# A change to a kernel

A Trainium2 kernel in raw Bass. Each change is traced through the code before it is run; then its result is given, and at the end why.

## The inputs

The reference program's inputs, by name, type and shape:

~~~text
L0_attn_x: float32 [8, 256, 128]
L0_attn_w_qkv: float32 [384, 128]
L0_attn_w_out: float32 [128, 128]
L0_ffn_w_gate_w: float32 [128, 8]
L0_ffn_w_gate_b: float32 [8]
L0_ffn_W1: float32 [8, 128, 32]
L0_ffn_b1: float32 [8, 32]
L0_ffn_W2: float32 [8, 32, 128]
L0_ffn_b2: float32 [8, 128]
L1_attn_w_kv_down: float32 [128, 128]
L1_attn_w_kv_up: float32 [128, 2048]
L1_attn_w_q: float32 [128, 1024]
L1_attn_w_out: float32 [1024, 128]
L1_ffn_w_in: float32 [512, 128]
L1_ffn_w_out: float32 [128, 256]
L1_ffn_w1: float32 [512, 128]
L1_ffn_w2: float32 [8, 128, 256]
L1_ffn_wg: float32 [2, 128]
L1_ffn_we: float32 [8, 128]
L1_ffn_gb: float32 [2]
L1_ffn_eb: float32 [8]
~~~

## The kernel

This version passes the check below. Parts that the changes do not touch are left out, as marked.

~~~python
from contextlib import ExitStack
import concourse.bass as bass
from concourse import mybir
F32 = mybir.dt.float32
F32R = mybir.dt.float32r
BF16 = mybir.dt.bfloat16
ALU = mybir.AluOpType
ACT = mybir.ActivationFunctionType
AX_X = mybir.AxisListType.X
B, S, D = 8, 256, 128
C = S // 128
NT = B * C
LH, LD = 16, 8
E = 8
SUB = 32
K_TOP = S // 2
NH, HD = 16, 64
NP = NH // 2
HID = 256
# ... lines 20 to 30 stand in the diff
        def sem(name):
            return ctx.enter_context(nc.semaphore(name))
        X = sb("X", [128, NT, D])
        wqkv = sb("wqkv", [128, 3 * D])
        wo0 = sb("wo0", [128, D])
        wg0 = sb("wg0", [128, E])
        bg0 = sb("bg0", [128, E])
        w1a = sb("w1a", [128, 2, 128])
# ... lines 39 to 85 stand in the diff
        gm = sb("gm", [128, NT, 1])
        gs = sb("gs", [128, NT, 1])
# ... lines 88 to 96 left out
        x2_hi, x2_lo = sb("x2_hi", [128, B, S], F32R), sb("x2_lo", [128, B, S], F32R)
# ... lines 98 to 115 left out
        acc4 = sums[:, :, 0:512].rearrange("p c (e d) -> p c e d", e=4)
        acc2 = sums[:, :, 512:768].rearrange("p c (e d) -> p c e d", e=2)
# ... lines 118 to 126 stand in the diff
            a_o a_ot a_to a_x a_ls a_v a_vs a3_va a3_rs a3_vec a3_xn a3_xT a3_hi a3_xs a3_lo a3_lg a3_lgs
# ... lines 128 to 131 left out
        def wait_apart(eng, *waits):
            values = []
            for _, value in waits:
                if not isinstance(value, int):
                    own = eng.alloc_register(f"apart{len(apart_regs)}")
                    apart_regs.append(own)
# ... lines 138 to 144 stand in the diff
            count = [0]
            def link(ins, start=None, apart=False):
                count[0] += 1
                ins.then_inc(s[name], 1)
                value = (0 if start is None else start) + base + count[0]
                if apart:
                    wait_apart(eng, (name, value))
# ... lines 152 to 171 stand in the diff
            return min(n, most) if isinstance(n, int) else n
        def mm3(pe, dst, w, m, start=True, stop=True, skip=False):
# ... lines 174 to 202 stand in the diff
            with sp.Fori(0, B) as b:
                sp.wait_ge(s["f_y"], b + 1)
                sp.dma_start(out[:, b, :, :], X[:, :, :].rearrange("p (b c) d -> p b c d", c=C)[:, b, :, :]).then_inc(s["out_done"], 16)
            sp.wait_ge(s["out_done"], 16 * B)
        Xb = X[:, :, :].rearrange("p (b c) d -> p b c d", c=C)
        gcb = gc[:, :, :].rearrange("p (b c) e -> p b c e", c=C)
# ... lines 209 to 237 stand in the diff
                pool.wait_ge(s["s3_o"], b + 1)
                root("s3", b + 1)
            pool.wait_ge(s["s3_h"], B)
            pool.memset(v65[:, :, :, :, HD:HD + 1], 1.0).then_inc(s["ones"], 1)
            def causal_zeros(k, p, b):
# ... lines 243 to 249 left out
            def next_latents(k, p, b):
# ... lines 251 to 253 left out
            def root3(k, p, b):
                if p == NP - 1:
# ... lines 256 to 262 stand in the diff
                    pool.wait_ge(s["f_pr"], 2 * n + 2)
                    pool.tensor_tensor(acc4[:, c], prod[:, c, 0:4, :], prod[:, c, 4:8, :], ALU.add).then_inc(s["f_ad"], 1)
                    pool.wait_ge(s["f_ad"], 2 * n + 1)
                    pool.tensor_tensor(acc2[:, c], acc4[:, c, 0:2, :], acc4[:, c, 2:4, :], ALU.add).then_inc(s["f_ad"], 1)
                    pool.wait_ge(s["f_ad"], 2 * n + 2)
# ... lines 268 to 288 stand in the diff
            with act.Fori(0, B) as b:
# ... lines 290 to 294 left out
                act.copy(x2_hi[:, b, :], PS[:, 3, 0:S]).then_inc(s["s3_hi"], 1)
                act.wait_ge(s["s3_lat"], b + 1)
                act.copy(lat_hi[:, b, :], PS[:, 4, 0:S]).then_inc(s["s3_lhi"], 1)
            act.wait_ge(s["ones"], 2)
            def high_parts(k, p, b):
# ... lines 300 to 302 left out
                for h in range(2):
                    for half in range(2):
                        last = act.activation(qq2[64 * half:64 * half + 64, p % 4, h, :], PS[64 * h:64 * h + 64, 0, 0:S], ACT.Copy,
                                              scale=float(HD) ** -0.5)
# ... lines 307 to 309 left out
            def maxima(k, p, b):
# ... lines 311 to 315 left out
            def exps(k, p, b):
# ... lines 317 to 327 left out
            def next_values(k, p, b):
                if not (isinstance(b, int) and b + 1 >= B):
                    keep_values(b + 1, p)
            def turned3(k, p, b):
                if p == NP - 1:
# ... lines 333 to 335 left out
                    act.copy(xT[:], PS[:, 6, 0:S]).then_inc(s["a3_xs"], 1)
                    act.copy(x3_hi[:, b, :], PS[:, 6, 0:S]).then_inc(s["a3_hi"], 1)
            def logits3(k, p, b):
                if p == NP - 1:
                    act.wait_ge(s["a3_lg"], b + 1)
                    lg = PS[:, 6, 0:C * 10].rearrange("p (c e) -> p c e", c=C)
                    act.copy(gateb[:, b, :, :], lg[:, :, 2:10])
# ... lines 343 to 349 stand in the diff
            act.activation(gd[:], ga[:], ACT.Exp).then_inc(s["s5g_e2"], 1)
            def gated(b, par):
# ... lines 352 to 354 left out
                act.activation(th, PS[:, 0:2, :].rearrange("p n (m t) -> p (n m) t", m=2), ACT.Tanh, scale=0.5).then_inc(s["f_th"], 1)
# ... lines 356 to 358 left out
                act.copy(hT_hi[:, par], hg).then_inc(s["f_ghi"], 1)
            gated(0, 0)
            gated(1, 1)
            with act.Fori(1, B // 2) as i:
                gated(2 * i, 0)
# ... lines 364 to 371 stand in the diff
                link(last, start, apart=True)
# ... lines 373 to 379 stand in the diff
                    last = v.tensor_scalar(xn[:, c, :], Xb[:, b, c, :], mv[:, c, 0:1], rstd[:, c:c + 1],
                                           ALU.subtract, ALU.mult)
                return last
# ... lines 383 to 419 stand in the diff
            wideE = [128, NT, E]
# ... lines 421 to 431 left out
            v.tensor_tensor(ga[:], gate[:], over(gm), ALU.subtract).then_inc(s["s2_d"], 1)
# ... lines 433 to 455 left out
            with v.Fori(0, B) as b:
                link, count = chain(v, "s3_vec")
                st = b * V3
# ... lines 459 to 477 left out
            def row_max(k, p, b):
# ... lines 479 to 483 left out
            def normalise(k, p, b):
# ... lines 485 to 492 left out
            def turned_y(k, p, b):
# ... lines 494 to 499 left out
                v.tensor_tensor(y_lo[:], ps, y_hi[:].bitcast(F32), ALU.subtract).then_inc(s["a_ylo"], 1)
            def output(k, p, b):
                if p == NP - 1:
                    v.wait_ge(s["a_o"], k + 1)
                    v.tensor_copy(oT[:], PS[:, 7, 0:S]).then_inc(s["a_ot"], 1)
            def residual(k, p, b):
                if p == NP - 1:
                    v.wait_ge(s["a_to"], b + 1)
                    v.tensor_tensor(Xb[:, b, :, :], Xb[:, b, :, :], PS[:, 7, S:2 * S].rearrange("p (c d) -> p c d", c=C), ALU.add).then_inc(s["a_x"], 1)
            def norm3(k, p, b):
                if p == NP - 1:
                    link, count = chain(v, "a3_vec")
                    wait_apart(v, ("a_x", b + 1))
                    moments(b, link, b * 2, "a3")
            def apply3(k, p, b):
                if p == NP - 1:
                    normalised(b, "a3", b + 1).then_inc(s["a3_xn"], 1)
            def low3(k, p, b):
# ... lines 518 to 524 stand in the diff
            link(v.tensor_tensor(gate[:], gate[:], bg1[:, None, 2:10].broadcast_to(wideE), ALU.add))
            link(v.tensor_reduce(gm[:], gc[:, :, 0:2], AX_X, ALU.max))
            link(v.memset(ga[:], 0.0))
            v.tensor_tensor(ga[:, :, 0:2], gc[:, :, 0:2], gm[:].broadcast_to([128, NT, 2]), ALU.subtract).then_inc(s["s5g_d"], 1)
# ... lines 529 to 575 left out
            def final(b):
# ... lines 577 to 580 left out
                v.tensor_tensor(Xb[:, b, :, :], Xb[:, b, :, :], acc1, ALU.add).then_inc(s["f_y"], 1)
            def ffn(b, par, more=True):
# ... lines 583 to 594 left out
            with v.Fori(0, B // 2 - 1) as i:
                ffn(2 * i + 1, 1)
                ffn(2 * i + 2, 0)
# ... lines 598 to 662 stand in the diff
                    last = pe.matmul(PS[:, 0, S * half:S * half + S], w1a[:, half, :], x1T[:, b, :], start=True, stop=True)
# ... lines 664 to 675 left out
                pe.wait_ge(s["s3_xn"], b + 1)
# ... lines 677 to 683 stand in the diff
                    pe.wait_ge(s["a_exp"], k - 1)
# ... lines 685 to 690 left out
            def turn_y(k, p, b):
                pe.wait_ge(s["a_yn"], k + 1)
                pe.wait_ge(s["a_vs"], upto(k + 5 + NV, B * NV))
# ... lines 694 to 701 left out
            def project(k, p, b):
# ... lines 703 to 707 left out
            def attend(k, p, b):
# ... lines 709 to 712 left out
                for c in range(C):
                    for h in range(2):
                        dst = PS[:, 5, 65 * (2 * c + h):65 * (2 * c + h) + 65]
# ... lines 716 to 719 left out
            def scores(k, p, b):
# ... lines 721 to 723 left out
                for h in range(2):
                    for c in range(C):
# ... lines 726 to 728 left out
                        last = pe.matmul(PS[:, 1 + h, 256 * c:256 * c + 128], identb[:], maskneg[:], start=False, stop=True,
                                         skip_group_check=True)
                last.then_inc(s["a_s"], 1)
            def values(b, g, *read):
                pe.wait_ge(s["a_ls"], b + 1)
                if read:
                    pe.wait_ge(s[read[0]], read[1])
                t, w = slice(128 * (g % 2), 128 * (g % 2) + 128), slice(S * (g // 2), S * (g // 2) + S)
                mm3(pe, PS[:, 6, 0:S], (ls_hi[:, t], ls_lo[:, t]), (wv_hi[:, w], wv_lo[:, w])).then_inc(s["a_v"], 1)
            def next_values(k, p, b, early=True):
                if early == (p > 0) and not (isinstance(b, int) and b + 1 >= B):
                    values(b + 1, p, *(("a_ylo", k - 4) if from_(k, 5) else ("a_vs", NV + k)))
            def first_values(k, p, b):
                next_values(k, p, b, early=False)
            def scores_t(k, p, b):
# ... lines 744 to 746 left out
                for h in range(2):
                    pe.matmul(PS[:, 3 + h, 0:384], sel2r[:, h, :], negc[:, p % 2, :], start=True, stop=False, skip_group_check=True)
                    for c in range(C):
                        t, kt = slice(128 * c, S), slice(128 * c, 128 * c + 128)
                        dst = PS[:, 3 + h, 256 * c:256 + 128 * c]
# ... lines 752 to 754 left out
            def add_output(k, p, b):
# ... lines 756 to 761 left out
            def turn_output(k, p, b):
                if p == NP - 1:
                    pe.wait_ge(s["a_ot"], b + 1)
                    for c in range(C):
                        last = pe.transpose(PS[:, 7, S + 128 * c:S + 128 * c + 128], oT[:, 128 * c:128 * c + 128], ident[:])
                    last.then_inc(s["a_to"], 1)
            def turn3(k, p, b):
                if p == NP - 1:
                    pe.wait_ge(s["a3_xn"], b + 1)
                    pe.wait_ge(s["a_vs"], upto(k + 10 + NV, B * NV))
                    pe.wait_ge(s["a_ylo"], upto(k + 5, NK))
                    transposes(6, xn, "a3_xT")
            def logits3(k, p, b):
                if p == NP - 1:
                    pe.wait_ge(s["a3_xs"], b + 1)
                    pe.wait_ge(s["a_vs"], upto(k + 11 + NV, B * NV))
                    pe.wait_ge(s["a3_lo"], b + 1)
                    pe.wait_ge(s["a_ylo"], upto(k + 6, NK))
                    for c in range(C):
                        last = pe.matmul(PS[:, 6, 10 * c:10 * c + 10], xT[:, 128 * c:128 * c + 128], wg1[:], start=True, stop=True)
# ... lines 782 to 789 stand in the diff
                if from_(b, 1):
# ... lines 791 to 823 left out
            with pe.Fori(0, B // 2 - 1) as i:
                hidden(2 * i + 2, 0)
                outputs(2 * i + 1, 1)
# ... lines 827 to 835 stand in the diff
    import concourse.bacc as _bacc
    from concourse.bass_utils import run_bass_kernel_spmd as _run
    i = {k: np.asarray(a) for k, a in inputs.items()}
    HDIM = NH * HD
    p = np.arange(128)
    j = np.arange(128)
    a = {
        "x": i["L0_attn_x"].reshape(NT, 128, D).transpose(1, 0, 2),
        "wqkv0": i["L0_attn_w_qkv"].T, "wout0": i["L0_attn_w_out"].T,
        "wgate0": i["L0_ffn_w_gate_w"], "bgate0": np.broadcast_to(i["L0_ffn_w_gate_b"], (128, E)),
        "w1_0": i["L0_ffn_W1"].reshape(2, 4, D, SUB).transpose(2, 0, 1, 3).reshape(128, 2, 128),
# ... lines 847 to 867 stand in the diff
    }
# ... lines 869 to 878 left out
~~~

## The check

Each version is built for the chip and then run in the instruction-level simulator with its race detector on. The run must end, and the outputs must be finite and agree with the reference within bounds. A version can fail by a data race, a semaphore race, a deadlock, NaN or inf, wrong values, a read of memory that it has not written, or a refusal by the build. The simulator fills memory that was never written with NaN and refuses most reads of bytes that still belong to an earlier tile.

## Change 1, to the kernel above

~~~diff
--- before.py
+++ after.py
@@ -20,11 +20,13 @@
 LN_EPS = 1e-5
 EPS = 1e-6
 NV = 4 * C
+KV = LH * (LD + 1) * LD
+CUTS = dict(down=128, kup=NH * HD, vup=NH * HD, q=NH * HD, out=NP * D, hid=1024, exp=2048, ffn=256)
+CHUNK = sum(CUTS.values()) // NT
 NK = B * NP
 LAST_LAG = 10
-def build(nc, x_in, wqkv0, wout0, wgate0, bgate0, w1_0, b1_0, w2_0, b2_0, wdown, wkup, wvup, wq1, wout1,
-          win1, w1_1, wff1, wexp1, wgate1, bgate1, c_ident, c_identb, c_causal, c_maskneg, c_mask4,
-          c_block, c_expand, c_sel2, c_desc, out):
+def build(nc, x_in, wqkv0, wout0, wgate0, bgate0, w1_0, b1_0, w2_0, b2_0, wcut, wgate1, bgate1,
+          c_ident, c_identb, c_causal, c_maskneg, c_expand, c_sel2, c_desc, out):
     with ExitStack() as ctx:
         def sb(name, shape, dt=F32):
             return ctx.enter_context(nc.sbuf_tensor(name, shape, dt))
@@ -39,47 +41,46 @@
         b1a = sb("b1a", [128, 2])
         w2a = sb("w2a", [128, 2, D])
         b2a = sb("b2a", [E, D])
-        wstage = sb("wstage", [128, 2, 1024])
-        wd_hi, wd_lo = sb("wd_hi", [128, 128], F32R), sb("wd_lo", [128, 128], F32R)
-        wk_hi, wk_lo = sb("wk_hi", [128, 1024], F32R), sb("wk_lo", [128, 1024], F32R)
-        wv_hi, wv_lo = sb("wv_hi", [128, 1024], F32R), sb("wv_lo", [128, 1024], F32R)
-        wq_hi, wq_lo = sb("wq_hi", [128, 1024], F32R), sb("wq_lo", [128, 1024], F32R)
-        wo_hi, wo_lo = sb("wo_hi", [128, 1024], F32R), sb("wo_lo", [128, 1024], F32R)
-        wh_hi, wh_lo = sb("wh_hi", [128, 1024], F32R), sb("wh_lo", [128, 1024], F32R)
-        we_hi, we_lo = sb("we_hi", [128, 2048], F32R), sb("we_lo", [128, 2048], F32R)
-        wf_hi, wf_lo = sb("wf_hi", [128, 256], F32R), sb("wf_lo", [128, 256], F32R)
+        wstage = sb("wstage", [128, 2, CHUNK])
+        whi, wlo = (sb(n, [128, NT * CHUNK], F32R) for n in ("whi", "wlo"))
+        at, parts = 0, {}
+        for name, cols in CUTS.items():
+            parts[name] = (whi[:, at:at + cols], wlo[:, at:at + cols])
+            at += cols
+        whic, wloc = (w[:, :].rearrange("p (k c) -> p k c", k=NT) for w in (whi, wlo))
+        (wd_hi, wd_lo), (wk_hi, wk_lo), (wv_hi, wv_lo), (wq_hi, wq_lo) = (parts[n] for n in ("down", "kup", "vup", "q"))
+        (wo_hi, wo_lo), (wh_hi, wh_lo), (we_hi, we_lo), (wf_hi, wf_lo) = (parts[n] for n in ("out", "hid", "exp", "ffn"))
         wg1 = sb("wg1", [128, 10])
         bg1 = sb("bg1", [128, 10])
         ident = sb("ident", [128, 128])
         identb = sb("identb", [128, 128], BF16)
         causal = sb("causal", [128, 128])
         maskneg = sb("maskneg", [128, 128], BF16)
-        mask4 = sb("mask4", [128, 4])
-        block9 = sb("block9", [128, LH, LD + 1])
+        ones = sb("ones", [128, 128])
         expand = sb("expand", [E, 2, 128], BF16)
         sel2 = sb("sel2", [2, 2, 128])
         sel2r = sb("sel2r", [2, 2, 128], F32R)
         desc = sb("desc", [128, E])
-        stats = sb("stats", [128, C, 6])
-        mv = sb("mv", [128, C, 2])
-        veps = sb("veps", [128, C])
-        rstd = sb("rstd", [128, C])
-        neghalf = sb("neghalf", [128, C])
+        stats = sb("stats", [128, NT, 6])
+        mv = sb("mv", [128, NT, 2])
+        veps = sb("veps", [128, NT])
+        rstd = sb("rstd", [128, NT])
+        neghalf = sb("neghalf", [128, NT])
+        rstd3 = rstd[:, :, None]
         xn = sb("xn", [128, C, D])
         xT = sb("xT", [128, S])
-        qkm = sb("qkm", [128, 2, S])
-        qk = sb("qk", [128, 2, S])
-        v9 = sb("v9", [128, C, LH, LD + 1])
+        oT = sb("oT", [128, S])
+        early = sb("early", [128, 2 * C * NH * (HD + 1)])
         mid = sb("mid", [128, 2 * 2 * 512])
-        qblk = mid[:, 0:4 * S].rearrange("p (j t) -> p j t", j=4)
-        k0 = sb("k0", [128, 128])
-        state = sb("state", [128, LH, LD + 1])
-        early = sb("early", [128, 2 * C * NH * (HD + 1)])
-        sm = early[:, B * S:B * S + LH * 128].rearrange("p (h t) -> p h t", h=LH)
-        den0 = sb("den0", [128, LH, 1])
-        rden0 = sb("rden0", [128, LH, 1])
+        kv = early[:, 0:3 * KV].rearrange("p (n a) -> p n a", n=3)
+        qk = early[:, 3 * KV:3 * KV + C * 2 * D].rearrange("p (c a) -> p c a", c=C)
+        nd = early[:, 3 * KV + C * 2 * D:3 * KV + C * 2 * D + KV // LD]
+        v9 = sb("v9", [128, C, LD + 1, LH])
+        neg = sb("neg", [128, 2 * D])
+        ex = sb("ex", [128, C, 2 * D])
+        mul = sb("mul", [128, KV])
+        den0 = sb("den0", [128, LH])
         o0 = sb("o0", [128, C, D])
-        oT = sb("oT", [128, S])
         x1T = early[:, 0:B * S].rearrange("p (b t) -> p b t", b=B)
         gate = sb("gate", [128, NT, E])
         ga, gb_, gc, gd = (sb(f"g{i}", [128, NT, E]) for i in range(4))
@@ -118,9 +119,9 @@
         acc1 = sums[:, :, 768:896]
         PS = ctx.enter_context(nc.psum_tensor("PS", [128, 8, 512], F32))
         block = ctx.enter_context(nc.Block())
-        names = """ld_x ld_c1 ld_w0 ld_w1 ld_st0 ld_st1 st_free ones w_split w_hi out_done
-            s1_va s1_rs s3_va s3_rs nh s1_xn s1_xT s1_xTs s1_qk s1_v s1_min s1_exp s1_phi s1_vs s1_blk s1_kT s1_k0 s1_st s1_stm
-            s1_sc s1_sm s1_pv s1_o s1_oT s1_oTs s1_pr s1_xn1 s1_x1T s1_x1s s1_lg s1_lgs s1_vec
+        names = """ld_x0 ld_x1 ld_x2 ld_x3 ld_w0 ld_w1 ld_st0 ld_st1 ones w_split w_hi out_done
+            s1_va s1_rs s3_va s3_rs nh s1_xn s1_xn1 s1_xT s1_xTs s1_qkv s1_rel s1_exp s1_vs s1_phi s1_kv s1_pre s1_mul
+            s1_red s1_o s1_oT s1_oTs s1_pr s1_res s1_x1T s1_x1s s1_lg s1_lgs s1_vec
             s2_vec s2_d s2_e s2_rt s2_rT s2_rTs s2_sel s2_dma
             s3_selc s3_h s3_g s3_m s3_hm s3_o s3_xn s3_xT s3_hi s3_lo s3_lat s3_lhi s3_llo s3_vec
             a_proj a_hi a_lo a_s a_max a_c a_cs a_st a_exp a_msk a_y a_rec a_yn a_yT a_yhi a_ylo
@@ -138,7 +139,7 @@
                     eng.reg_mov(own, value)
                     value = own
                 values.append(value)
-            eng.wait_ge(s["ld_x"], 16)
+            eng.wait_ge(s["ld_x0"], 16)
             for (name, _), value in zip(waits, values):
                 eng.wait_ge(s[name], value)
         def chain(eng, name, base=0):
@@ -152,20 +153,28 @@
                 else:
                     eng.wait_ge(s[name], value)
             return link, count
-        def pipeline(eng, stages):
-            def steps(b, count=NP):
+        def pipeline(eng, stages, per, total, peel, tail, last):
+            def steps(b, count=per):
                 for p in range(count):
                     for lag, stage in stages:
-                        k = NP * b + (p - lag)
-                        if isinstance(k, int) and not 0 <= k < NK:
+                        k = per * b + (p - lag)
+                        if isinstance(k, int) and not 0 <= k < total:
                             continue
-                        stage(k, (p - lag) % NP, b + (p - lag) // NP)
-            steps(0)
-            steps(1)
-            with eng.Fori(2, B - 1) as b:
+                        stage(k, (p - lag) % per, b + (p - lag) // per)
+            blocks = total // per
+            for b in range(peel):
                 steps(b)
-            steps(B - 1)
-            steps(B, LAST_LAG)
+            with eng.Fori(peel, blocks - tail) as b:
+                steps(b)
+            for b in range(blocks - tail, blocks):
+                steps(b)
+            steps(blocks, last)
+        def tiles(eng, stages):
+            pipeline(eng, stages, C, NT, 3, 1, 4)
+        def pairs(eng, stages):
+            pipeline(eng, stages, NP, NK, 2, 1, LAST_LAG)
+        def sequences(eng, stages):
+            pipeline(eng, stages, 2, B, 2, 0, 1)
         def from_(k, n):
             return not isinstance(k, int) or k >= n
         def upto(n, most):
@@ -174,29 +183,25 @@
             pe.matmul(dst, w[0], m[1], start=start, stop=False, skip_group_check=skip)
             pe.matmul(dst, w[1], m[0], start=False, stop=False, skip_group_check=skip)
             return pe.matmul(dst, w[0], m[0], start=False, stop=stop, skip_group_check=skip)
-        def c1024(w):
-            return w
-        cut = [(wdown, wd_hi[:], wd_lo[:], 128), (wkup, wk_hi[:], wk_lo[:], 1024),
-               (wvup, wv_hi[:], wv_lo[:], 1024), (wq1, wq_hi[:], wq_lo[:], 1024),
-               (wout1, wo_hi[:], wo_lo[:], 1024), (win1, wh_hi[:, 0:512], wh_lo[:, 0:512], 512),
-               (w1_1, wh_hi[:, 512:1024], wh_lo[:, 512:1024], 512),
-               (wexp1[:, 0:1024], we_hi[:, 0:1024], we_lo[:, 0:1024], 1024),
-               (wexp1[:, 1024:2048], we_hi[:, 1024:2048], we_lo[:, 1024:2048], 1024),
-               (wff1, wf_hi[:], wf_lo[:], 256)]
         @block.sync
         def _(sp):
-            sp.dma_start(X[:], x_in).then_inc(s["ld_x"], 16)
-            for dst, src in ((ident, c_ident), (wqkv, wqkv0), (mask4, c_mask4), (causal, c_causal),
-                             (block9, c_block), (wo0, wout0), (wg0, wgate0)):
+            for n in range(4):
+                sp.dma_start(X[:, 4 * n:4 * n + 4, :], x_in[:, 4 * n:4 * n + 4, :]).then_inc(s[f"ld_x{n}"], 16)
+                if n == 0:
+                    for dst, src in ((ident, c_ident), (wqkv, wqkv0)):
+                        sp.dma_start(dst[:], src).then_inc(s["ld_w0"], 16)
+            for dst, src in ((causal, c_causal), (wo0, wout0), (wg0, wgate0)):
                 sp.dma_start(dst[:], src).then_inc(s["ld_w0"], 16)
+            for n in range(2):
+                sp.dma_start(wstage[:, n, :], wcut[:, n, :]).then_inc(s[f"ld_st{n}"], 16)
             for dst, src in ((bg0, bgate0), (w1a, w1_0), (b1a, b1_0), (w2a, w2_0), (b2a, b2_0),
                              (expand, c_expand), (identb, c_identb), (maskneg, c_maskneg),
                              (sel2, c_sel2), (desc, c_desc), (wg1, wgate1), (bg1, bgate1)):
                 sp.dma_start(dst[:], src).then_inc(s["ld_w1"], 16)
-            for n, (src, _, _, cols) in enumerate(cut):
-                if n >= 2:
-                    sp.wait_ge(s["w_split"], n - 1)
-                sp.dma_start(wstage[:, n % 2, 0:cols], src).then_inc(s[f"ld_st{n % 2}"], 16)
+            with sp.Fori(1, B) as b:
+                for c in range(C):
+                    sp.wait_ge(s["w_split"], C * b + (c - 1))
+                    sp.dma_start(wstage[:, c, :], wcut[:, C * b + c, :]).then_inc(s[f"ld_st{c}"], 16)
             sp.wait_ge(s["s2_sel"], 1)
             for b in range(B):
                 sp.dma_start(sele[:, b, :], selb[E * b:E * b + E, :]).then_inc(s["s2_dma"], 16)
@@ -209,29 +214,33 @@
         gateb = gate[:, :, :].rearrange("p (b c) e -> p b c e", c=C)
         @block.gpsimd
         def _(pool):
-            pool.memset(v9[:, :, :, LD:LD + 1], 1.0).then_inc(s["ones"], 1)
+            pool.memset(v9[:, :, LD, :], 1.0)
+            pool.memset(ones[:], 1.0).then_inc(s["ones"], 1)
             pool.memset(neghalf[:], -0.5).then_inc(s["nh"], 1)
             pool.wait_ge(s["nh"], 1)
-            def root(stage, n):
+            def root(stage, n, tiles=C):
                 pool.wait_ge(s[stage + "_va"], n)
-                pool.tensor_tensor(rstd[:], veps[:], neghalf[:], ALU.pow).then_inc(s[stage + "_rs"], 1)
-            def split(n):
-                _, hi, lo, cols = cut[n]
-                pool.wait_ge(s[f"ld_st{n % 2}"], 16 * (n // 2 + 1))
-                pool.tensor_copy(hi, wstage[:, n % 2, 0:cols]).then_inc(s["w_hi"], 1)
-                pool.wait_ge(s["w_hi"], n + 1)
-                pool.tensor_tensor(lo, wstage[:, n % 2, 0:cols], hi.bitcast(F32), ALU.subtract).then_inc(s["w_split"], 1)
-            pool.wait_ge(s["ld_w0"], 16 * 7)
-            with pool.Fori(0, B) as b:
-                root("s1", 2 * b + 1)
-                pool.wait_ge(s["s1_phi"], b + 1)
-                pool.tensor_tensor(qblk, qk[:, 0:1, :].broadcast_to([128, 4, S]),
-                                   mask4[:, :, None].broadcast_to([128, 4, S]), ALU.mult).then_inc(s["s1_blk"], 1)
-                root("s1", 2 * b + 2)
-            for n in range(len(cut)):
-                split(n)
+                pool.tensor_tensor(rstd[:, 0:tiles], veps[:, 0:tiles], neghalf[:, 0:tiles], ALU.pow).then_inc(s[stage + "_rs"], 1)
+            def key_values(k, c, b):
+                if c == 0 and from_(k, 4):
+                    pool.wait_ge(s["s1_pre"], k - 2)
+                if c == 1 and from_(k, 2):
+                    pool.wait_ge(s["s1_pre"], k - 1)
+                pool.wait_ge(s["s1_vs"], k + 1)
+                pool.wait_ge(s["s1_phi"], k + 1)
+                slot = kv[:, b % 2, :] if c == 0 else kv[:, 2, :]
+                pool.tensor_tensor(slot.rearrange("p (e h d) -> p e h d", e=LD + 1, h=LH),
+                                   v9[:, c, :, :][:, :, :, None].broadcast_to([128, LD + 1, LH, LD]),
+                                   qk[:, c, D:2 * D].rearrange("p (h d) -> p h d", h=LH)[:, None, :, :].broadcast_to([128, LD + 1, LH, LD]),
+                                   ALU.mult).then_inc(s["s1_kv"], 1)
+            def cut_low(k, c, b):
+                pool.wait_ge(s["w_hi"], k + 1)
+                pool.tensor_tensor(wloc[:, k, :], wstage[:, c, :], whic[:, k, :].bitcast(F32), ALU.subtract).then_inc(s["w_split"], 1)
+            root("s1", 1, NT)
+            tiles(pool, ((1, key_values), (1, cut_low)))
+            root("s1", 2, NT)
             pool.wait_ge(s["ld_w1"], 16 * 12)
-            pool.tensor_copy(sel2r[:], sel2[:]).then_inc(s["w_hi"], 1)
+            pool.tensor_copy(sel2r[:], sel2[:]).then_inc(s["w_split"], 1)
             pool.wait_ge(s["s2_dma"], 16 * B)
             with pool.Fori(0, B) as b:
                 pool.tensor_copy(selc[:], sele[:, b, :]).then_inc(s["s3_selc"], 1)
@@ -256,7 +265,7 @@
                     root("a3", b + 1)
             pool.wait_ge(s["s3_llo"], B)
             latents(0)
-            pipeline(pool, ((0, next_latents), (3, causal_zeros), (7, root3)))
+            pairs(pool, ((0, next_latents), (3, causal_zeros), (7, root3)))
             with pool.Fori(0, B) as b:
                 for c in range(C):
                     n = C * b + c
@@ -268,21 +277,41 @@
                     pool.tensor_tensor(acc1[:, c], acc2[:, c, 0, :], acc2[:, c, 1, :], ALU.add).then_inc(s["f_s1"], 1)
         @block.scalar
         def _(act):
+            def turned_output(k, c, b):
+                act.wait_ge(s["s1_oT"], k + 1)
+                if from_(k, 2):
+                    act.wait_ge(s["s1_pr"], k - 1)
+                act.copy(oT[:, 128 * c:128 * c + 128], PS[:, 6, 128:256]).then_inc(s["s1_oTs"], 1)
+            def turned_tokens(k, c, b):
+                act.wait_ge(s["s1_xT"], k + 1)
+                if from_(k, 2):
+                    act.wait_ge(s["s1_qkv"], k - 1)
+                act.copy(xT[:, 128 * c:128 * c + 128], PS[:, 6, 0:128]).then_inc(s["s1_xTs"], 1)
+            def exponentials(k, c, b):
+                act.wait_ge(s["s1_qkv"], k + 1)
+                act.activation(neg[:], PS[:, 7, 0:2 * D], ACT.Relu, scale=-1.0).then_inc(s["s1_rel"], 1)
+                if from_(k, 2):
+                    act.wait_ge(s["s1_kv"], k - 1)
+                act.copy(v9[:, c, 0:LD, :], PS[:, 7, 2 * D:3 * D].rearrange("p (h e) -> p e h", h=LH)).then_inc(s["s1_vs"], 1)
+                if from_(k, 2):
+                    act.wait_ge(s["s1_phi"], k - 1)
+                act.wait_ge(s["s1_rel"], k + 1)
+                act.activation(ex[:, c, :], neg[:], ACT.Exp, scale=-1.0).then_inc(s["s1_exp"], 1)
+            def cut_high(k, c, b):
+                act.wait_ge(s[f"ld_st{c}"], 16 * (b + 1))
+                act.copy(whic[:, k, :], wstage[:, c, :]).then_inc(s["w_hi"], 1)
             act.wait_ge(s["ones"], 1)
-            with act.Fori(0, B) as b:
-                act.wait_ge(s["s1_xT"], b + 1)
-                act.copy(xT[:], PS[:, 0, 0:S]).then_inc(s["s1_xTs"], 1)
-                act.wait_ge(s["s1_v"], b + 1)
-                act.copy(v9[:, :, :, 0:LD], PS[:, 2, 0:S].rearrange("p (c h d) -> p c h d", c=C, h=LH)).then_inc(s["s1_vs"], 1)
-                act.wait_ge(s["s1_min"], b + 1)
-                act.activation(qkm[:], qkm[:], ACT.Exp).then_inc(s["s1_exp"], 1)
-                act.wait_ge(s["s1_kT"], b + 1)
-                act.copy(k0[:], PS[:, 2, 0:128]).then_inc(s["s1_k0"], 1)
-                act.wait_ge(s["s1_oT"], b + 1)
-                act.copy(oT[:], PS[:, 0, 0:S]).then_inc(s["s1_oTs"], 1)
+            tiles(act, ((4, turned_output), (1, exponentials), (1, cut_high), (0, turned_tokens)))
+            def turned1(b, par, _):
                 act.wait_ge(s["s1_x1T"], b + 1)
-                act.copy(xT[:], PS[:, 0, 0:S]).then_inc(s["s1_x1s"], 1)
-                act.copy(x1T[:, b, :], PS[:, 0, 0:S]).then_inc(s["s1_x1s"], 1)
+                if from_(b, 2):
+                    act.wait_ge(s["s1_lg"], b - 1)
+                act.copy((xT, oT)[par][:], PS[:, par, 0:S]).then_inc(s["s1_x1s"], 1)
+                act.copy(x1T[:, b, :], PS[:, par, 0:S]).then_inc(s["s1_x1s"], 1)
+            def logits1(b, par, _):
+                act.wait_ge(s["s1_lg"], b + 1)
+                act.copy(gateb[:, b, :, :], PS[:, 2 + par, 0:C * E].rearrange("p (c e) -> p c e", c=C)).then_inc(s["s1_lgs"], 1)
+            sequences(act, ((0, turned1), (1, logits1)))
             act.wait_ge(s["s2_d"], 1)
             act.activation(gb_[:], ga[:], ACT.Exp).then_inc(s["s2_e"], 1)
             act.wait_ge(s["ld_w1"], 16 * 12)
@@ -343,7 +372,7 @@
                     act.copy(gcb[:, b, :, 0:2], lg[:, :, 0:2]).then_inc(s["a3_lgs"], 1)
             for g in range(NV):
                 keep_values(0, g)
-            pipeline(act, ((0, high_parts), (2, maxima), (0, next_values), (9, turned3), (10, logits3), (3, exps)))
+            pairs(act, ((0, high_parts), (2, maxima), (0, next_values), (9, turned3), (10, logits3), (3, exps)))
             act.wait_ge(s["s5g_d"], 1)
             act.activation(gb_[:], ga[:], ACT.Exp).then_inc(s["s5g_e"], 1)
             act.wait_ge(s["s5g_d"], 2)
@@ -364,8 +393,19 @@
                 gated(2 * i + 1, 1)
         @block.vector
         def _(v):
-            v.wait_ge(s["ld_x"], 16)
-            v.wait_ge(s["ld_w0"], 16 * 7)
+            def moments_all(n, x_ready):
+                for k in range(NT):
+                    if x_ready:
+                        x_ready(k)
+                    last = v.bn_stats(stats[:, k, :], X[:, k, :])
+                last.then_inc(s["s1_vec"], 1)
+                v.wait_ge(s["s1_vec"], 2 * n - 1)
+                for k in range(NT):
+                    last = v.bn_aggr(mv[:, k, :], stats[:, k, :])
+                last.then_inc(s["s1_vec"], 1)
+                v.wait_ge(s["s1_vec"], 2 * n)
+                v.tensor_scalar(veps[:], mv[:, :, 1], LN_EPS, None, ALU.add).then_inc(s["s1_va"], 1)
+                v.wait_ge(s["s1_rs"], n)
             def moments(b, link, start, stage):
                 for c in range(C):
                     last = v.bn_stats(stats[:, c, :], Xb[:, b, c, :])
@@ -373,7 +413,7 @@
                 for c in range(C):
                     last = v.bn_aggr(mv[:, c, :], stats[:, c, :])
                 link(last, start)
-                v.tensor_scalar(veps[:], mv[:, :, 1], LN_EPS, None, ALU.add).then_inc(s[stage + "_va"], 1)
+                v.tensor_scalar(veps[:, 0:C], mv[:, 0:C, 1], LN_EPS, None, ALU.add).then_inc(s[stage + "_va"], 1)
             def normalised(b, stage, n):
                 v.wait_ge(s[stage + "_rs"], n)
                 for c in range(C):
@@ -383,37 +423,55 @@
             def layernorm(b, link, start, stage, n):
                 moments(b, link, start, stage)
                 return normalised(b, stage, n)
-            V1 = 9
-            with v.Fori(0, B) as b:
-                link, count = chain(v, "s1_vec")
-                st = b * V1
-                layernorm(b, link, st, "s1", 2 * b + 1).then_inc(s["s1_xn"], 1)
-                v.wait_ge(s["s1_qk"], b + 1)
-                v.tensor_scalar(qkm[:], PS[:, 1, :].rearrange("p (n t) -> p n t", n=2), 0.0, None, ALU.min).then_inc(s["s1_min"], 1)
-                v.wait_ge(s["s1_exp"], b + 1)
-                v.scalar_tensor_tensor(out=qk[:], in0=PS[:, 1, :].rearrange("p (n t) -> p n t", n=2), scalar=0.0,
-                                       in1=qkm[:], op0=ALU.max, op1=ALU.add).then_inc(s["s1_phi"], 1)
-                v.wait_ge(s["s1_st"], b + 1)
-                v.tensor_tensor(state[:], PS[:, 2, 128:272].rearrange("p (h d) -> p h d", h=LH), block9[:], ALU.mult).then_inc(s["s1_stm"], 1)
-                for c in range(C):
-                    v.wait_ge(s["s1_sc"], b * C + c + 1)
-                    if c:
-                        v.wait_ge(s["s1_pv"], b * C + c)
-                    v.tensor_tensor(sm, PS[:, 3:7, :].rearrange("p g (j t) -> p (g j) t", j=4),
-                                    causal[:, None, :].broadcast_to([128, LH, 128]), ALU.mult).then_inc(s["s1_sm"], 1)
-                    v.wait_ge(s["s1_pv"], b * C + c + 1)
-                    pv = PS[:, 7, 0:144].rearrange("p (h d) -> p h d", h=LH)
-                    link(v.tensor_scalar(den0[:], pv[:, :, LD:LD + 1], EPS, None, ALU.max), st)
-                    link(v.reciprocal(rden0[:], den0[:]), st)
-                    v.tensor_tensor(o0[:, c, :].rearrange("p (h d) -> p h d", h=LH), pv[:, :, 0:LD],
-                                    rden0[:].broadcast_to([128, LH, LD]), ALU.mult).then_inc(s["s1_o"], 1)
-                v.wait_ge(s["s1_pr"], b + 1)
-                link(v.tensor_tensor(Xb[:, b, :, :], Xb[:, b, :, :], PS[:, 1, 0:S].rearrange("p (c d) -> p c d", c=C), ALU.add), st, apart=True)
-                layernorm(b, link, st, "s1", 2 * b + 2).then_inc(s["s1_xn1"], 1)
-                wait_apart(v, ("s1_lg", b + 1))
-                v.tensor_copy(gateb[:, b, :, :], PS[:, 7, 256:256 + C * E].rearrange("p (c e) -> p c e", c=C)).then_inc(s["s1_lgs"], 1)
-                N1 = count[0]
-            assert N1 == V1, N1
+            def part_ready(k):
+                if k % 4 == 0:
+                    v.wait_ge(s[f"ld_x{k // 4}"], 16)
+            moments_all(1, part_ready)
+            def apply1(k, c, b):
+                if from_(k, 2):
+                    v.wait_ge(s["s1_xT"], k - 1)
+                v.tensor_scalar(xn[:, c, :], X[:, k, :], mv[:, k, 0:1], rstd3[:, k, :],
+                                ALU.subtract, ALU.mult).then_inc(s["s1_xn"], 1)
+            def features(k, c, b):
+                if from_(k, 2):
+                    v.wait_ge(s["s1_kv"], k - 1)
+                    v.wait_ge(s["s1_mul"], k - 1)
+                v.wait_ge(s["s1_exp"], k + 1)
+                v.scalar_tensor_tensor(out=qk[:, c, :], in0=PS[:, 7, 0:2 * D], scalar=0.0,
+                                       in1=ex[:, c, :], op0=ALU.max, op1=ALU.add).then_inc(s["s1_phi"], 1)
+            def times_queries(k, c, b):
+                v.wait_ge(s["s1_pre"], k + 1)
+                v.tensor_tensor(mul[:].rearrange("p (g e a) -> p g e a", g=3, e=3),
+                                PS[:, 3 * c:3 * c + 3, 0:3 * D].rearrange("p g (e a) -> p g e a", e=3),
+                                qk[:, c, 0:D][:, None, None, :].broadcast_to([128, 3, 3, D]), ALU.mult).then_inc(s["s1_mul"], 1)
+            def attention(k, c, b):
+                v.wait_ge(s["s1_mul"], k + 1)
+                v.tensor_reduce(nd, mul[:].rearrange("p (n d) -> p n d", d=LD), AX_X, ALU.add).then_inc(s["s1_red"], 1)
+                v.wait_ge(s["s1_red"], 3 * k + 1)
+                v.tensor_scalar(den0[:], nd[:, LH * LD:LH * LD + LH], EPS, None, ALU.max).then_inc(s["s1_red"], 1)
+                v.wait_ge(s["s1_red"], 3 * k + 2)
+                v.reciprocal(den0[:], den0[:]).then_inc(s["s1_red"], 1)
+                v.wait_ge(s["s1_red"], 3 * k + 3)
+                if from_(k, 2):
+                    v.wait_ge(s["s1_oT"], k - 1)
+                v.tensor_tensor(o0[:, c, :].rearrange("p (h e) -> p e h", h=LH),
+                                nd[:, 0:LH * LD].rearrange("p (e h) -> p e h", e=LD),
+                                den0[:][:, None, :].broadcast_to([128, LD, LH]), ALU.mult).then_inc(s["s1_o"], 1)
+            def residual1(k, c, b):
+                v.wait_ge(s["s1_pr"], k + 1)
+                v.tensor_tensor(X[:, k, :], X[:, k, :], PS[:, 3 * c + 2, 3 * D:4 * D], ALU.add).then_inc(s["s1_res"], 1)
+            tiles(v, ((0, apply1), (3, times_queries), (4, residual1), (1, features), (3, attention)))
+            v.wait_ge(s["s1_res"], NT)
+            moments_all(2, None)
+            def apply1b(b, par, _):
+                if from_(b, 2):
+                    v.wait_ge(s["s1_x1T"], b - 1)
+                for c in range(C):
+                    k = C * b + c
+                    last = v.tensor_scalar((xn, o0)[par][:, c, :], X[:, k, :], mv[:, k, 0:1], rstd3[:, k, :],
+                                           ALU.subtract, ALU.mult)
+                last.then_inc(s["s1_xn1"], 1)
+            sequences(v, ((0, apply1b),))
             link, _ = chain(v, "s2_vec")
             v.wait_ge(s["s1_lgs"], B)
             v.wait_ge(s["ld_w1"], 16 * 12)
@@ -518,7 +576,7 @@
                 if p == NP - 1:
                     v.wait_ge(s["a3_hi"], b + 1)
                     v.tensor_tensor(x3_lo[:, b, :], PS[:, 6, 0:S], x3_hi[:, b, :].bitcast(F32), ALU.subtract).then_inc(s["a3_lo"], 1)
-            pipeline(v, ((5, turned_y), (6, output), (0, low_parts), (1, row_max), (9, low3), (4, normalise), (6, residual), (7, norm3), (8, apply3)))
+            pairs(v, ((5, turned_y), (6, output), (0, low_parts), (1, row_max), (9, low3), (4, normalise), (6, residual), (7, norm3), (8, apply3)))
             v.wait_ge(s["a3_lgs"], B)
             link, _ = chain(v, "s5g_vec")
             link(v.tensor_tensor(gc[:, :, 0:2], gc[:, :, 0:2], bg1[:, None, 0:2].broadcast_to([128, NT, 2]), ALU.add))
@@ -598,65 +656,69 @@
             ffn(B - 1, 1, more=False)
         @block.tensor
         def _(pe):
-            pe.wait_ge(s["ld_w0"], 16 * 7)
             def transposes(bank, src, sem_name):
                 for c in range(C):
                     last = pe.transpose(PS[:, bank, 128 * c:128 * c + 128], src[:, c, :], ident[:])
                 last.then_inc(s[sem_name], 1)
-            with pe.Fori(0, B) as b:
-                pe.wait_ge(s["s1_xn"], b + 1)
-                transposes(0, xn, "s1_xT")
-                pe.wait_ge(s["s1_xTs"], b + 1)
-                for n in range(2):
-                    last = pe.matmul(PS[:, 1, S * n:S * n + S], wqkv[:, D * n:D * n + D], xT[:], start=True, stop=True)
-                last.then_inc(s["s1_qk"], 1)
-                for c in range(C):
-                    last = pe.matmul(PS[:, 2, 128 * c:128 * c + 128], xT[:, 128 * c:128 * c + 128], wqkv[:, 2 * D:3 * D],
-                                     start=True, stop=True)
-                last.then_inc(s["s1_v"], 1)
-                pe.wait_ge(s["s1_phi"], b + 1)
-                pe.wait_ge(s["s1_vs"], b + 1)
-                pe.transpose(PS[:, 2, 0:128], qk[:, 1, 0:128], ident[:]).then_inc(s["s1_kT"], 1)
-                pe.wait_ge(s["s1_k0"], b + 1)
-                pe.matmul(PS[:, 2, 128:272], k0[:], v9[:, 0, :, :].rearrange("p h d -> p (h d)"), start=True, stop=True).then_inc(s["s1_st"], 1)
-                pe.wait_ge(s["s1_blk"], b + 1)
-                for c in range(C):
-                    if c:
-                        pe.wait_ge(s["s1_sm"], b * C + c)
-                    for g in range(4):
-                        last = pe.matmul(PS[:, 3 + g, :].rearrange("p (j t) -> p j t", j=4),
-                                         qk[32 * g:32 * g + 32, 1, 128 * c:128 * c + 128],
-                                         qblk[32 * g:32 * g + 32, :, 128 * c:128 * c + 128], start=True, stop=True)
-                    last.then_inc(s["s1_sc"], 1)
-                    pe.wait_ge(s["s1_sm"], b * C + c + 1)
-                    if c:
-                        pe.wait_ge(s["s1_o"], b * C + c)
-                        pe.wait_ge(s["s1_stm"], b + 1)
-                        pe.matmul(PS[:, 7, 0:144], qk[:, 0, 128:256], state[:].rearrange("p h d -> p (h d)"),
-                                  start=True, stop=False, skip_group_check=True)
-                    for h in range(LH):
-                        last = pe.matmul(PS[:, 7, 9 * h:9 * h + 9], sm[:, h, :], v9[:, c, h, :], start=(c == 0), stop=True,
-                                         skip_group_check=True)
-                    last.then_inc(s["s1_pv"], 1)
-                pe.wait_ge(s["s1_o"], C * b + C)
-                transposes(0, o0, "s1_oT")
-                pe.wait_ge(s["s1_oTs"], b + 1)
-                for c in range(C):
-                    last = pe.matmul(PS[:, 1, 128 * c:128 * c + 128], oT[:, 128 * c:128 * c + 128], wo0[:], start=True, stop=True)
-                last.then_inc(s["s1_pr"], 1)
+            def turn_output(k, c, b):
+                pe.wait_ge(s["s1_o"], k + 1)
+                pe.wait_ge(s["s1_xTs"], upto(k + 4, NT))
+                if from_(k, 1):
+                    pe.wait_ge(s["s1_oTs"], k)
+                pe.transpose(PS[:, 6, 128:256], o0[:, c, :], ident[:]).then_inc(s["s1_oT"], 1)
+            def turn_tokens(k, c, b):
+                pe.wait_ge(s["s1_xn"], k + 1)
+                if from_(k, 1):
+                    pe.wait_ge(s["s1_xTs"], k)
+                if from_(k, 4):
+                    pe.wait_ge(s["s1_oTs"], k - 3)
+                pe.transpose(PS[:, 6, 0:128], xn[:, c, :], ident[:]).then_inc(s["s1_xT"], 1)
+            def project1(k, c, b):
+                pe.wait_ge(s["s1_xTs"], k + 1)
+                if from_(k, 1):
+                    pe.wait_ge(s["s1_phi"], k)
+                pe.matmul(PS[:, 7, 0:3 * D], xT[:, 128 * c:128 * c + 128], wqkv[:], start=True, stop=True).then_inc(s["s1_qkv"], 1)
+            def project_output(k, c, b):
+                pe.wait_ge(s["s1_oTs"], k + 1)
+                pe.matmul(PS[:, 3 * c + 2, 3 * D:4 * D], oT[:, 128 * c:128 * c + 128], wo0[:], start=True, stop=True).then_inc(s["s1_pr"], 1)
+            def states(k, c, b):
+                pe.wait_ge(s["s1_kv"], k + 1)
+                if from_(k, 2):
+                    pe.wait_ge(s["s1_mul"], k - 1)
+                for g in range(3):
+                    if g == 2 and from_(k, 2):
+                        pe.wait_ge(s["s1_res"], k - 1)
+                    w, dst = slice(3 * D * g, 3 * D * g + 3 * D), PS[:, 3 * c + g, 0:3 * D]
+                    if c == 0:
+                        last = pe.matmul(dst, causal[:], kv[:, b % 2, w], start=True, stop=True)
+                    else:
+                        pe.matmul(dst, causal[:], kv[:, 2, w], start=True, stop=False)
+                        last = pe.matmul(dst, ones[:], kv[:, b % 2, w], start=False, stop=True)
+                last.then_inc(s["s1_pre"], 1)
+            pe.wait_ge(s["ld_w0"], 16 * 5)
+            pe.wait_ge(s["ones"], 1)
+            tiles(pe, ((4, turn_output), (1, project1), (4, project_output), (2, states), (0, turn_tokens)))
+            def turn1(b, par, _):
                 pe.wait_ge(s["s1_xn1"], b + 1)
-                transposes(0, xn, "s1_x1T")
-                pe.wait_ge(s["s1_x1s"], 2 * b + 2)
-                for c in range(C):
-                    last = pe.matmul(PS[:, 7, 256 + E * c:256 + E * c + E], xT[:, 128 * c:128 * c + 128], wg0[:], start=True, stop=True)
+                if from_(b, 2):
+                    pe.wait_ge(s["s1_x1s"], 2 * b - 2)
+                for c in range(C):
+                    last = pe.transpose(PS[:, par, 128 * c:128 * c + 128], (xn, o0)[par][:, c, :], ident[:])
+                last.then_inc(s["s1_x1T"], 1)
+            def logits1(b, par, _):
+                pe.wait_ge(s["s1_x1s"], 2 * b + 1)
+                if from_(b, 2):
+                    pe.wait_ge(s["s1_lgs"], b - 1)
+                for c in range(C):
+                    last = pe.matmul(PS[:, 2 + par, E * c:E * c + E], (xT, oT)[par][:, 128 * c:128 * c + 128], wg0[:], start=True, stop=True)
                 last.then_inc(s["s1_lg"], 1)
+            sequences(pe, ((0, turn1), (1, logits1)))
             pe.wait_ge(s["s2_rt"], 1)
             for c in range(C):
                 last = pe.transpose(PS[0:B * E, 0, 128 * c:128 * c + 128], route[:, c, :, :].rearrange("p b e -> p (b e)"), ident[:])
             last.then_inc(s["s2_rT"], 1)
             pe.wait_ge(s["ld_w1"], 16 * 12)
-            pe.wait_ge(s["w_split"], len(cut))
-            pe.wait_ge(s["w_hi"], len(cut) + 1)
+            pe.wait_ge(s["w_split"], NT + 1)
             pe.wait_ge(s["s2_dma"], 16 * B)
             with pe.Fori(0, B) as b:
                 for half in range(2):
@@ -677,7 +739,7 @@
                 transposes(3, xn, "s3_xT")
                 pe.wait_ge(s["s3_hi"], b + 1)
                 pe.wait_ge(s["s3_lo"], b + 1)
-                mm3(pe, PS[:, 4, 0:S], (wd_hi[:], wd_lo[:]), (x2_hi[:, b, :], x2_lo[:, b, :])).then_inc(s["s3_lat"], 1)
+                mm3(pe, PS[:, 4, 0:S], (wd_hi, wd_lo), (x2_hi[:, b, :], x2_lo[:, b, :])).then_inc(s["s3_lat"], 1)
                 pe.wait_ge(s["s3_llo"], b + 1)
             def turn_max(k, p, b):
                 if from_(k, 2):
@@ -782,8 +844,8 @@
                     last.then_inc(s["a3_lg"], 1)
             for g in range(NV):
                 values(0, g, *(("a_vs", g) if g else ()))
-            pipeline(pe, ((0, project), (5, turn_y), (1, scores), (2, turn_max), (0, next_values), (4, attend), (0, first_values), (9, turn3),
-                          (10, logits3), (6, turn_output), (3, scores_t), (5, add_output)))
+            pairs(pe, ((0, project), (5, turn_y), (1, scores), (2, turn_max), (0, next_values), (4, attend), (0, first_values), (9, turn3),
+                       (10, logits3), (6, turn_output), (3, scores_t), (5, add_output)))
             pe.wait_ge(s["a3_lo"], B)
             pe.wait_ge(s["a3_lgs"], B)
             def hidden(b, par):
@@ -827,9 +889,8 @@
                 hidden(2 * i + 3, 1)
                 outputs(2 * i + 2, 0)
             outputs(B - 1, 1)
-_INS = ["x", "wqkv0", "wout0", "wgate0", "bgate0", "w1_0", "b1_0", "w2_0", "b2_0", "wdown", "wkup", "wvup",
-        "wq1", "wout1", "win1", "w1_1", "wff1", "wexp1", "wgate1", "bgate1", "c_ident", "c_identb", "c_causal",
-        "c_maskneg", "c_mask4", "c_block", "c_expand", "c_sel2", "c_desc"]
+_INS = ["x", "wqkv0", "wout0", "wgate0", "bgate0", "w1_0", "b1_0", "w2_0", "b2_0", "wcut", "wgate1", "bgate1",
+        "c_ident", "c_identb", "c_causal", "c_maskneg", "c_expand", "c_sel2", "c_desc"]
 def kernel(**inputs):
     import ml_dtypes
     import numpy as np
@@ -847,21 +908,18 @@
         "b1_0": i["L0_ffn_b1"].reshape(2, 128).T,
         "w2_0": i["L0_ffn_W2"].reshape(2, 128, D).transpose(1, 0, 2),
         "b2_0": i["L0_ffn_b2"],
-        "wdown": i["L1_attn_w_kv_down"],
-        "wkup": i["L1_attn_w_kv_up"][:, :HDIM], "wvup": i["L1_attn_w_kv_up"][:, HDIM:],
-        "wq1": i["L1_attn_w_q"],
-        "wout1": i["L1_attn_w_out"].reshape(NP, 128, D).transpose(1, 0, 2).reshape(128, NP * D),
-        "win1": i["L1_ffn_w_in"].T, "w1_1": i["L1_ffn_w1"].T,
-        "wff1": i["L1_ffn_w_out"].T.reshape(2, 128, D).transpose(1, 0, 2).reshape(128, 2 * D),
-        "wexp1": i["L1_ffn_w2"].transpose(2, 0, 1).reshape(2, 128, E, D).transpose(1, 0, 2, 3).reshape(128, 2 * E * D),
+        "wcut": np.concatenate([
+            i["L1_attn_w_kv_down"], i["L1_attn_w_kv_up"][:, :HDIM], i["L1_attn_w_kv_up"][:, HDIM:], i["L1_attn_w_q"],
+            i["L1_attn_w_out"].reshape(NP, 128, D).transpose(1, 0, 2).reshape(128, NP * D),
+            i["L1_ffn_w_in"].T, i["L1_ffn_w1"].T,
+            i["L1_ffn_w2"].transpose(2, 0, 1).reshape(2, 128, E, D).transpose(1, 0, 2, 3).reshape(128, 2 * E * D),
+            i["L1_ffn_w_out"].T.reshape(2, 128, D).transpose(1, 0, 2).reshape(128, 2 * D)], axis=1).reshape(128, NT, CHUNK),
         "wgate1": np.concatenate([i["L1_ffn_wg"], i["L1_ffn_we"]]).T,
         "bgate1": np.broadcast_to(np.concatenate([i["L1_ffn_gb"], i["L1_ffn_eb"]]), (128, 10)),
         "c_ident": np.eye(128, dtype=np.float32),
         "c_identb": np.eye(128, dtype=ml_dtypes.bfloat16),
         "c_causal": (j[None, :] >= p[:, None]).astype(np.float32),
         "c_maskneg": np.where(j[None, :] > p[:, None], -1e30, 0.0).astype(ml_dtypes.bfloat16),
-        "c_mask4": ((p[:, None] // LD) % 4 == np.arange(4)).astype(np.float32),
-        "c_block": np.broadcast_to(((p[:, None] // LD) == np.arange(LH))[:, :, None], (128, LH, LD + 1)).astype(np.float32),
         "c_expand": (np.arange(E)[:, None, None] == 4 * np.arange(2)[None, :, None] + j // SUB).astype(ml_dtypes.bfloat16),
         "c_sel2": np.broadcast_to(np.eye(2, dtype=np.float32)[:, :, None], (2, 2, 128)),
         "c_desc": np.broadcast_to(np.arange(E, 0, -1, dtype=np.float32), (128, E)),
~~~

### Trace

1. The diff in order.
- Constants: KV = 16·9·8 = 1152; CUTS sums to 128+4·1024+1024+2048+256 = 7552; CHUNK = 7552/16 = 472.
- Buffers: `whi`/`wlo` replace eight pairs; `ones`, `neg`, `ex`, `mul`, `kv`, `qk`, `nd`, `v9` are new or reshaped; moments widen to NT.
- `wait_apart` moves to `ld_x0`; semaphore names change.
- `pipeline` gains per, total, peel, tail, last; `tiles`, `pairs`, `sequences` wrap it.
- sync: X loads in four parts, weights through `wcut`.
- gpsimd: `key_values`, `cut_low`, `root` with a width.
- scalar: `turned_output`, `exponentials`, `cut_high`, `turned_tokens`, then `turned1`, `logits1`.
- vector: `moments_all` and six stages.
- tensor: in the tile stages, states in banks 0-5, transposes in bank 6, `project1` in bank 7.
- host: `wcut`, and dropped masks.

2. Cuts. The offsets of parts are down 0, kup 128, vup 1152, q 2176, out 3200, hid 4224, exp 5248, ffn 7296, end 7552. The host concatenates down, kup, vup, q, out, in+w1 (512+512), exp, ffn: the same order. Parts are APs now, so `(wd_hi, wd_lo)` without `[:]` fits, and slices such as `wv_hi[:, w]` slice an AP. The earlier code sliced tensors to the same effect.

3. Early carve. 3·1152 = 3456, plus 512 = 3968, plus 144 = 4112. `early` holds 2·2·16·65 = 4160, so it fits. `x1T` is `early[:, 0:2048]` and overlaps kv slots 0 and 1. It is written by ACT `turned1` after `s1_x1T`, which follows `s1_xn1`, which follows V's wait on `s1_res` = 16. `s1_res` follows all `s1_pr`, which PE issued after the states matmuls and which `s1_oTs` ties to `s1_mul`. All kv reads are complete by then. v65 presumably shares `early`; its memset waits `s3_h` = B as before. Growth elsewhere: `mul` 1152 floats, `neg` 256, `ex` 512, `ones` 128; removed are qkm 512, qk 512, k0, state, block9, and wstage falls from 2048 to 944. The total shrinks or stays near.

4. Tiles pipeline: per 2, total 16, peel 3, tail 1, last 4. Blocks 0,1,2 are peeled, Fori(3, 7), block 7, then steps(8, 4), covering steps up to 19. With lag 4, k reaches 15 at step 19. In the loop k = 2b+p−lag is at least 6−4 = 2, so `from_(k, 2)` is true properly for lag 4. For guards `from_(k, 4)`: key_values at lag 1 has k ≥ 5, and turn_tokens at lag 0 has k ≥ 6. Fine. `upto(k + 4, NT)` in turn_output: loop k max is 2·6+1−4 = 9, giving 13; static afterwards. Pairs: peel 2, tail 1 equals the old shape. Sequences: per 2, total 8, blocks 4, peel 2, tail 0, so Fori(2, 4), then steps(4, 1), k = 8−lag. With lag 1, k = 7. In the loop stage `b` is named k = 2b'+p−1 ≥ 3; parity (p−1)%2 is static. Good.

5. X loads and moments. part_ready waits each part at k = 0,4,8,12. Round 1: `s1_vec` 1, 2, then `s1_va` 1; Pool waits `nh` 1 then `root("s1", 1, NT)` and V waits `s1_rs` 1. Is the mv read in the veps instruction ordered? Wait `s1_vec` ≥ 2n: yes. Round 2 overwrites stats after its first readers: stats WAR is behind `s1_vec` 2. veps rewrite comes after `s1_rs` 1. mv rewrite against apply1's reads: `s1_res` = 16 implies it. rstd rewrite by Pool follows `s1_va` 2. Stage 3's `mv` rewrite in `moments` comes after `s3` waits, downstream of `s1_xn1`.

6. PE start. `ld_w0` counts ident, wqkv, causal, wo0, wg0 = 5, waited as 80. `ones` ≥ 1: the two Pool memsets, only the second increments. Does `ones` 1 prove the `v9[:, :, LD, :]` memset finished? The readers of v9's LD row are Pool's own key_values; memset and tensor_tensor touch the same partitions per core, and the Trainium skill's page on the GPSIMD engine says a core starts N+1 after its share of N. Pool also waits on `s1_vs` later. A race detector may want a semaphore, but Pool waits `nh`, incremented after the v9 memset and queued behind it, before any use. The old code had the same `ones` then `nh` form: there the v9 memset itself incremented `ones`, and PE waited on ACT's `s1_vs`, ACT having waited `ones`. Here the reader is Pool, which executes in order, with two later instructions completed (`nh` 1). In-order completion on one engine makes this sound.

7. Weight stream. Loads n = 0,1 initial, 16 each. Loop b from 1: c=0 waits `w_split` ≥ 2b−1, c=1 ≥ 2b. b=1: w_split 1 means cut_low(0) done. cut_low waits `w_hi` k+1, so ACT has read the slot too. `ld_st{c}` ≥ 16(b+1) in cut_high at k = 2b+c: right. Each slot has one DMA in flight. cut_high is lag 1 with stage `b` = b + (p−1)//2, matching k. PE waits `w_split` 17: 16 plus sel2r. The Pool cut reads `wstage` after `w_hi`, which follows the DMA transitively.

8. Banks. Stage rows: states write PS bank 3c+g, columns 0:384; project_output writes bank 3c+2, columns 384:512. times_queries(k) reads banks 3c..3c+2, so PE must not write those banks then. project_output(k) in bank 3c+2 waits `s1_oTs` k+1, which follows `s1_mul` k+1. The next write there is states(k+2), guarded by `s1_mul` k+1 and, for g = 2, `s1_res` k+1. `s1_mul` read of k+2 in bank 3c+2 comes after `s1_pre` k+3. Could project_output(k) on PE coincide with times_queries(k+2) on V? states(k+2) g=2 waits residual1(k), so project_output(k) is done. Good.
PE order in a step at j: turn_output(j−4), project1(j−1), project_output(j−4), states(j−2), turn_tokens(j).
Start flags: project_output with start=True clears bits of bank 3c+2; nothing is accumulating there, as states(k) of that parity has closed. For odd k, `start=True` then `start=False` are adjacent.

9. Bank 6: turn_tokens(k) writes 0:128 and ACT reads it; turn_output writes 128:256. turn_tokens(k) waits `s1_xTs` k and `s1_oTs` k−3, i.e. turned_output(k−4) read. PE's previous turn_output is k−4, in the same step earlier. Good. turn_output(k) waits `s1_xTs` k+4: tokens up to k+3, the last issued. `s1_oTs` k: prior. Good.
Bank 7: project1(k) waits `s1_phi` k; is ACT's copy of v and Relu of k−1 done? `s1_phi` k needs `s1_exp` k, and ACT's Exp is queued behind the v9 copy; the copy increments `s1_vs` before Exp in FIFO completion. V's features(k) reads bank 7 only after `s1_exp` k+1, so ACT's reads are finished. PSUM 384 columns fit a bank.

10. ACT hazards. `neg` is rewritten by Relu(k) after Exp(k−1) read it: is it ordered? ACT waits `s1_qkv` k+1, PE's project1(k) waited `s1_phi` k, which waited `s1_exp` k. Closed. `ex` slot c: waits `s1_phi` k−1, i.e. features(k−2). xT slot c: `s1_qkv` k−1 covers k−2. v9 slot: `s1_kv` k−1 covers k−2. oT slot: `s1_pr` k−1.

11. V hazards. qk slot c at features(k): `s1_kv` k−1 and `s1_mul` k−1 cover k−2. `mul` is rewritten by times_queries(k) after attention(k−1)'s reduce: V waited `s1_red` 3(k−1)+1. `nd` rewritten by reduce(k) while o0(k−1) product read it; is its `s1_o` waited? V order: times_queries(k) waits `s1_pre`, no tie to `s1_o`. This is same-engine WAR, with strict FIFO and intervening instructions times_queries(k), features and a `s1_mul` k+1 wait. That wait on a later instruction's completion covers it. `den0` is likewise covered. xn slot: `s1_xT` k−1. o0 slot: `s1_oT` k−1.
V order in step j: apply1(j), times_queries(j−3), residual1(j−4), features(j−1), attention(j−3).

12. Deadlock at a middle step j = 8. V: apply1(8) waits `s1_xT` 7 (token 6). times_queries(5) waits `s1_pre` 6: states(5), PE step 7. PE states(5) waits `s1_kv` 6: Pool step 6, needing phi(5) from V step 6. It also waits `s1_mul` 4 (V step 6) and `s1_res` 4: residual1(3), V step 7. residual1(3) waits `s1_pr` 4: project_output(3), PE step 7, earlier than states(5). It needs `s1_oTs` 4 from ACT step 7 first stage, needing turn_output(3), PE step 7, needing `s1_o` 4: attention(3), V step 6. It also needs `s1_xTs` 7: token 6, ACT step 6. V step 7 before residual1(3): times_queries(4) needs states(4), PE step 6. project1(6), PE step 7, needs `s1_phi` 6, V step 6. V features(7) in step 8 waits `s1_exp` 8: ACT step 8, needing project1(7), PE step 8, with `s1_phi` 7 from V step 7. turn_output(4) opens PE step 8 and needs `s1_o` 5: V step 7. No cycle.
Pool key_values(7) waits for `s1_pre` 6: states(5). Pool key_values(6): c=0, `s1_pre` 4: states(3), the last reader of slot b%2 = 1, kv(2). Right. `s1_phi` 7 in V needs `s1_kv` 6 only. No cycle. Block parity: in the Fori `b % 2` is runtime and b is a loop expression shifted by (p−1)//2 = −1 at p=0.

13. Question: does a runtime `kv[:, b % 2, :]` with rearrange build? The printed passing code uses `p % 4` only on static p, but slices with `b` dynamically. In the printed lines the modulo of a loop variable is a new form: `negc[:, p % 2, :]` is static as well. Whether expressions support `%` rests on the library; `b + (p−lag)//NP` uses addition only. The register value is snapped, and bass expressions are lowered to register operations. No printed line proves a refusal.

14. Layout check. kv index is e,h,d; `mul` g,e,a with 384 each = 3 e's × 128 (h,d): 9 e's. Reduce over d gives n = e·16+h, 144. Denominator is at 128:144, matching `v9[:, c, LD, :]` = 1. States: causal as lhsT, [key, query] with j ≥ p: prefix. Odd tiles add ones·kv(even). q at qk 0:D, k at D:2D; phi = max(x,0)+exp(min(x,0)); neg = relu(−x), exp(−neg): equal. o0 is written h-major. Times operands: one PSUM input, one SBUF. The PSUM read `PS[:, 3c:3c+3, 0:384]` as 4-D p,g,e,a; kept within dims.
key_values operands: v9 view [p, e, h, d-broadcast], qk view [p, e-broadcast, h, d]: four dims.

15. Phase change. turn1(0) writes bank 0 columns 0:256, after `s1_xn1` 1, behind `s1_res` 16; banks 0-3 are free. turn1(b) waits `s1_x1s` 2b−2: both copies of b−2 (2(b−2)+2). logits1(b) waits `s1_x1s` 2b+1: the first copy of b, while ACT still reads bank par; the matmul writes bank 2+par, so no conflict. ACT turned1(b) rewrites xT/oT after `s1_lg` b−1. logits bank: `s1_lgs` b−1 read. apply1b writes o0 for odd parity; `s1_x1T` b−1 covers b−2. First use of xT and xn: previous readers are complete through `s1_res`. V's s2 writes start at `s1_lgs` 8. Route's transpose into bank 0: `s2_rt` follows `s1_lgs` 8, and `x1s` second copy of 7 precedes logits1(7) on ACT. Stage 3 reading x1T is behind the same chain. Pool's sel2r waits `ld_w1` 192: 12 loads, correct. Removed `w_hi` extra is not awaited.

16. Weighed. The tile pipeline's counts agree at first, middle and last trips; buffers and banks close. The riskiest access is states(k+2) over bank 3c+2, closed by `pe.wait_ge(s["s1_res"], k - 1)`, next to `b % 2` on a loop value, whose acceptance no printed line decides. The forecast is a pass.

Verdict before the run: it passes the check (chance of passing: 72 in 100).

### Result

The version passed the check.

## Why change 1 passed

A near version failed with a semaphore race:

~~~text
SemaphoreRace: DVE (I-1496) waits for semaphore $100 ld_x >= 16, which can be met by SP (I-52) (incremented it to 16) and also by SP (I-57) (incremented it to 64): on hardware the wait may pass after either.
~~~

From that version to this one:

~~~diff
--- before.py
+++ after.py
@@ -120,5 +120,5 @@
         PS = ctx.enter_context(nc.psum_tensor("PS", [128, 8, 512], F32))
         block = ctx.enter_context(nc.Block())
-        names = """ld_x ld_w0 ld_w1 ld_st0 ld_st1 ones w_split w_hi out_done
+        names = """ld_x0 ld_x1 ld_x2 ld_x3 ld_w0 ld_w1 ld_st0 ld_st1 ones w_split w_hi out_done
             s1_va s1_rs s3_va s3_rs nh s1_xn s1_xn1 s1_xT s1_xTs s1_qkv s1_rel s1_exp s1_vs s1_phi s1_kv s1_pre s1_mul
             s1_red s1_o s1_oT s1_oTs s1_pr s1_res s1_x1T s1_x1s s1_lg s1_lgs s1_vec
@@ -140,5 +140,5 @@
                     value = own
                 values.append(value)
-            eng.wait_ge(s["ld_x"], 16)
+            eng.wait_ge(s["ld_x0"], 16)
             for (name, _), value in zip(waits, values):
                 eng.wait_ge(s[name], value)
@@ -187,5 +187,5 @@
         def _(sp):
             for n in range(4):
-                sp.dma_start(X[:, 4 * n:4 * n + 4, :], x_in[:, 4 * n:4 * n + 4, :]).then_inc(s["ld_x"], 16)
+                sp.dma_start(X[:, 4 * n:4 * n + 4, :], x_in[:, 4 * n:4 * n + 4, :]).then_inc(s[f"ld_x{n}"], 16)
                 if n == 0:
                     for dst, src in ((ident, c_ident), (wqkv, wqkv0)):
@@ -426,5 +426,5 @@
             def part_ready(k):
                 if k % 4 == 0:
-                    v.wait_ge(s["ld_x"], 16 * (k // 4 + 1))
+                    v.wait_ge(s[f"ld_x{k // 4}"], 16)
             moments_all(1, part_ready)
             def apply1(k, c, b):
@@ -436,4 +436,5 @@
                 if from_(k, 2):
                     v.wait_ge(s["s1_kv"], k - 1)
+                    v.wait_ge(s["s1_mul"], k - 1)
                 v.wait_ge(s["s1_exp"], k + 1)
                 v.scalar_tensor_tensor(out=qk[:, c, :], in0=PS[:, 7, 0:2 * D], scalar=0.0,
~~~

Splitting the load of X into four DMAs was where this could most easily have broken. All four add to one semaphore's count in the near version, so `v.wait_ge(s["ld_x"], 16 * (k // 4 + 1))` at k = 0, 4 and 8 waits for part of the total, a value that no single load owns. The message says so: DVE's `ld_x >= 16` can be met by SP I-52 (to 16) and by SP I-57 (to 64). I-52 and I-57 are likely the first and last X loads.

This version keeps it right with `then_inc(s[f"ld_x{n}"], 16)`, `v.wait_ge(s[f"ld_x{k // 4}"], 16)` and `ld_x0` in `wait_apart`: each semaphore has one increment and reaches 16 once. The original kernel had one X load, so its `ld_x` was safe.

The rule comes from the message. The Trainium skill's DMA page gives the chip side: DMAs in flight on one semaphore can fill each other's count, so 16 need not mean the first part landed. The near diff also adds `v.wait_ge(s["s1_mul"], k - 1)`, which orders `times_queries(k - 2)` before `features(k)` rewrites its `qk` slot. Its removal alone was not run.

The trace in hindsight. Step 5 reached the deciding place, noting that `part_ready` "waits each part at k = 0,4,8,12", but never asked why each part has its own semaphore. Step 7 did note one DMA in flight per staging slot.

Step 12 is false in "`s1_phi` 7 in V needs `s1_kv` 6 only": `features(6)` waits for `s1_kv` 5, plus `s1_mul` 5 and `s1_exp` 7. No cycle appears with the right values either.

Step 11 rightly closed the `qk` slot by both waits. Step 3's "presumably" about `v65` is a guess on left-out lines. The pass settles step 13's doubt: `b % 2` on a loop value builds. It also bears out the checker's acceptance of step 6's `v9` memset; chip behaviour was not run.

To carry over. When one DMA load is split into several that may be in flight together, check every wait on its semaphore, shared helpers included: a wait for part of the total needs a semaphore whose every uncounted increment is ordered after the wait or after the increments that the wait counts, and one semaphore per load gives that.
